# Retention, cross- and self-attention, then a top-two mixture-of-experts layer

A Trainium2 kernel in raw Bass, and a series of changes to it. Each change is traced through the code, then its result is given.

The first phase runs three attention kinds, `ret`, `cross` and `self`, over NG groups of four 128-row tiles each, with the rows held in `xs`. `attention()` walks slots `s`, and in each slot every engine's queue receives its share of several groups at different stages. `Count` objects give each stage one or more semaphores, and a wait such as `f_r(g - 4)` names the count that a given group must have reached. Routed rows are scattered into the DRAM tensor `buf`, small tables are computed, and `barrier()` closes the phase. `moe_phase` then loads blocks of 128 rows per expert, runs two matmuls with a Gelu between them, scatters the results into `ydst`, and combines, normalises and stores them in NS steps with rotating buffers.

## The inputs

The reference program's inputs, by name, type and shape:

~~~text
x: float32 [128, 64, 128]
ctx_1024: float32 [128, 64, 128]
L0_attn_Wq: float32 [128, 128]
L0_attn_bq: float32 [128]
L0_attn_Wk: float32 [128, 128]
L0_attn_bk: float32 [128]
L0_attn_Wv: float32 [128, 128]
L0_attn_bv: float32 [128]
L0_attn_Wg: float32 [128, 128]
L0_attn_bg: float32 [128]
L0_attn_Wo: float32 [128, 128]
L0_attn_bo: float32 [128]
L0_attn_gamma: float32 [128]
L0_attn_beta: float32 [128]
L0_xattn_wq_w: float32 [128, 128]
L0_xattn_wq_b: float32 [128]
L0_xattn_wk_w: float32 [128, 128]
L0_xattn_wk_b: float32 [128]
L0_xattn_wv_w: float32 [128, 128]
L0_xattn_wv_b: float32 [128]
L0_xattn_wo_w: float32 [128, 128]
L0_xattn_wo_b: float32 [128]
L0_ffn_w_qkv: float32 [128, 384]
L0_ffn_w_o: float32 [128, 128]
L0_ffn_g1: float32 [128]
L0_ffn_b1: float32 [128]
L0_ffn_wg: float32 [128, 8]
L0_ffn_w1: float32 [8, 128, 512]
L0_ffn_bb1: float32 [8, 512]
L0_ffn_w2: float32 [8, 512, 128]
L0_ffn_bb2: float32 [8, 128]
L0_ffn_g2: float32 [128]
L0_ffn_b2: float32 [128]
~~~

## The kernel

This version passes the check below. Parts that the changes do not touch are left out, as marked.

~~~python
from contextlib import ExitStack
import numpy as np
import concourse.bass as bass
from concourse import mybir
F32 = mybir.dt.float32
F16 = mybir.dt.float16
BF16 = mybir.dt.bfloat16
U32 = mybir.dt.uint32
ALU = mybir.AluOpType
ACT = mybir.ActivationFunctionType
AX_X = mybir.AxisListType.X
P = 128
S = 64
H = 16
DH = 8
GT = 4
GW = GT * P
EPS = 1e-5
SCALE = DH ** -0.5
E_N = 8
F_N = 512
FC = F_N // P
KINDS = ("ret", "cross", "self")
RW = P + 2
REGION = 66
SPARE = E_N - 1
TRASH = 2 * (E_N + SPARE) * P
COLS = ["a_bq", "a_bk", "a_bg", "a_gamma", "a_beta", "x_bq", "x_bk", "x_bv", "ones_row", "k_zero",
        *(f"slot{i}" for i in range(8))]
ROWS = ["a_bv", "a_bo", "x_bo", "g1", "b1", "g2", "b2"]
HEAD_ROWS = np.array([(8 * (p // 64) + p % 8) * DH + p // 8 % 8 for p in range(P)])
def shape_constants():
    ident = np.eye(P, dtype=np.float32)
    s = np.arange(P) % S
    diff = np.arange(S)[None, :] - s[:, None]
    decay = np.where(diff >= 0, np.power(np.float32(0.99), diff.astype(np.float32)), 0).astype(np.float32)
    decay = (decay * np.float32(SCALE)).astype(np.float32)
    mask_t = np.where(diff >= 0, 0, -1e30).astype(np.float32)
    mask_s = np.where(diff <= 0, 0, -1e30).astype(np.float32)
    ones_row = np.zeros(P, np.float32)
    ones_row[[6, 7, 70, 71]] = 1
    return ident, np.concatenate([decay, mask_t, mask_s], 1), ones_row
def routing_constants(tiles):
    f = np.float32
    p = np.arange(P)[:, None]
    ids = TRASH + 2 * (np.arange(tiles)[None] * P + p)
    pads = np.zeros((E_N + SPARE, P, RW), f)
    pads[:, :, P] = 2 * np.arange((E_N + SPARE) * P).reshape(-1, P)
    pads = pads.reshape(-1, RW)
    return {"const_ids": ids.astype(f), "const_tri": np.triu(np.ones((P, P), f), 1),
            "const_rev": (E_N - np.arange(E_N, dtype=f))[None], "const_steps": np.arange(tiles, dtype=f)[None] * P,
            "const_blocks": np.arange(2 * tiles + E_N, dtype=f)[None],
            "const_region": np.tile(np.arange(E_N, dtype=f) * REGION * P, 2 * GT)[None], "const_pads": pads,
            "const_rows": np.arange(1, 2 * tiles + E_N, dtype=f)[None] * P}
class Count:
    def __init__(self, sems, inc):
        self.sems, self.inc = sems, inc
    def of(self, i):
        return self.sems[i % len(self.sems)]
    def __call__(self, i):
        return self.sems[i % len(self.sems)], max(i // len(self.sems) + 1, 0) * self.inc
def build(nc, x, ctxt, wmats, cols, rows, const_ident, const_masks, const_ids, const_tri, const_rev, const_steps, const_blocks, const_region, const_pads, const_rows, wg, w1, bb1t, w2, bb2, out):
    T_N = x.shape[0] * x.shape[1]
    NT = T_N // P
    NG = NT // GT
# ... lines 66 to 68 left out
    def sb(name, shape, dt=F32):
        return in_ctx[-1].enter_context(nc.sbuf_tensor(name, shape, dt))
    def sems(name, n):
        return [ctx.enter_context(nc.semaphore(f"{name}{r}")) for r in range(n)]
    def count(name, inc=1, turns=1):
        return Count(sems(name, turns), inc)
# ... lines 75 to 81 left out
    MT = 4
    NS = NT // MT
    U = 2 * NT
    NBLK = U + E_N - 1
    WW = 2 * F_N + FC + P
    W1, W2, B1, B2 = 0, F_N, 2 * F_N, 2 * F_N + FC
    buf = nc.dram_tensor("block_rows", ((E_N * REGION + 1 + SPARE) * P, RW), F32).ap()
    ydst = nc.dram_tensor("expert_rows", (TRASH + 2 * T_N, P), F32).ap()
# ... lines 90 to 114 left out
    W = sb("W", [P, wmats.shape[0], P])
# ... lines 116 to 139 left out
    O = [sb(f"O{p}", [P, GT, P]) for p in range(2)]
    OT = [sb(f"OT{p}", [P, GW]) for p in range(2)]
# ... lines 142 to 144 left out
    bank = ctx.enter_context(nc.psum_tensor("bank", [P, 8, 512], F32))
    S_BANK, T_BANK, PV_BANK = 0, 2, 4
    bankA, bankB = bank[:, 6, :], bank[:, 7, :]
    x2 = nc.dram_tensor("x2_scratch", (T_N, P), F32).ap()
    s_w, s_fill, s_set, s_bar, s_choice = (ctx.enter_context(nc.semaphore(n)) for n in (
# ... lines 150 to 169 left out
    def barrier():
        for e in (pe, dve, act, sp):
            e.drain().then_inc(s_bar, 1)
        for e in (pe, dve, act, pool, sp):
            e.wait_ge(s_bar, 4)
    l_ident, l_first, l_col, l_row, l_masks, l_others = (ctx.enter_context(nc.semaphore(n)) for n in (
        "l_ident", "l_first", "l_col", "l_row", "l_masks", "l_others"))
    xg = xf.rearrange("(q t p) d -> q p t d", t=GT, p=P)
    FIRST = 3
    def sp_rows(q):
        sp.dma_start(xs[:, q * GT:(q + 1) * GT, 0:P], xg[q]).then_inc(l_x.of(q), 16)
    by_row = wmats.rearrange("w p n -> p w n")
    sp.dma_start(ident[:, :], const_ident).then_inc(l_ident, 16)
    sp_rows(0)
    sp.dma_start(W[:, 0:5, :], by_row[:, 0:5, :]).then_inc(l_first, 16)
    sp.dma_start(col[:, :], cols).then_inc(l_col, 16)
    sp.dma_start(masks_f[:, :], const_masks).then_inc(l_masks, 16)
# ... lines 187 to 192 left out
    for b in [*Qz, *Kst, *mx, *Vh]:
        letters = " ".join("abc"[:len(b.shape) - 1])
        flat = b.ap() if len(b.shape) == 2 else b[tuple([slice(None)] * len(b.shape))].rearrange(f"p {letters} -> p ({letters})")
        engine = (pool, dve)[settings % 2]
        engine.memset(flat, 1.0 if b in Vh else 0.0).then_inc(s_set, 1)
        settings += 1
    pool.memset(minus_half[:, :], -0.5).then_inc(s_set, 1)
# ... lines 200 to 208 left out
    for p in range(2):
        flat = Kst[p][:, :, :].rearrange("p j t -> p (j t)")
        dve.tensor_scalar(flat, flat, ones_k, None, ALU.add).then_inc(s_set, 1)
    dve.tensor_copy(ident16[:, :], ident[:, :]).then_inc(s_set, 1)
    dve.tensor_copy(identb[:, :], ident[:, :]).then_inc(s_set, 1)
    dve.tensor_copy(masks_b[:, :, :].rearrange("p m s -> p (m s)"), masks_f[:, S:]).then_inc(s_set, 1)
    settings += 5
# ... lines 216 to 221 left out
    CHOICE = 12
# ... lines 223 to 231 left out
                 for e_ in range(E_N))]
    def sp_mixture(j):
        if j < len(mixture):
            sp.dma_start(*mixture[j]).then_inc(s_w, 16)
        else:
            sp.dma_start(buf[(E_N * REGION + 1) * P:, :], const_pads[E_N * P:, :]).then_inc(s_fill, 16)
            sp.dma_start(buf[0:E_N * REGION * P, :].rearrange("(e r) w -> e r w", e=E_N)[:, 0:P, :],
                         const_pads[0:E_N * P, :].rearrange("(e p) w -> e p w", p=P)).then_inc(s_fill, 16)
    LS, LT = 5, 10
    GROUPS = 3 * NG
    TILES = GROUPS * GT
    END = TILES + 30
    def kind(g):
        return KINDS[g // NG]
    def column(name):
        return col[:, COLS.index(name):COLS.index(name) + 1]
    def brow(name):
        return row[:, ROWS.index(name), :].unsqueeze(1).broadcast_to([P, GT, P])
    def weights_of(g):
        w0 = {"ret": 0, "cross": 5, "self": 9}[kind(g)]
        return {n: W[:, w0 + j, :] for j, n in enumerate("QKVOG") if n != "G" or kind(g) == "ret"}
    def tiles_of(g):
        return xs[:, g % NG * GT:(g % NG + 1) * GT, 0:P]
    def group_rows(ap, g):
        return ap.rearrange("(q t p) d -> q p t d", t=GT, p=P)[g % NG]
    def upper(n):
        return P32[n % 2][:, :].bitcast(BF16)[:, 1::2]
    def softmaxed(g):
        return g - NG
    def routed(g):
        return g - 2 * NG
    def last(g):
        return 2 * NG <= g < GROUPS
    def begun(g):
        return 0 <= g < GROUPS
    def sp_load_context(g):
        sp.wait_ge(*f_cT(g - NG - 2))
        sp.dma_start(cg[g % 2][:, :, :], group_rows(ctxf, g)).then_inc(l_c.of(g - NG), 16)
    def sp_stack(g):
        sp.wait_ge(*f_T(GT * (g - 2) + GT - 1))
        sp.wait_ge(*f_ql(g))
        for i in range(2):
            for term, q in enumerate((qh, qh, ql)):
                sp.dma_start(Qz[g % 2][2 * term + i:P:8, i, :, :], q[g % 2][i:P:2, :]).then_inc(l_Q.of(g), 16)
        sp.wait_ge(*f_kl(g))
        for i in range(2):
            for term, k in enumerate((kh, kl, kh)):
                sp.dma_start(Kst[g % 2][2 * term + i:P:8, :, :], k[g % 2][i:P:2, :]).then_inc(l_K.of(g), 16)
    def sp_maxima(g):
        m = softmaxed(g)
        sp.wait_ge(*f_T(GT * (g - 2) + GT - 1))
        sp.wait_ge(*f_mTs(m))
        for i in range(2):
            sp.dma_start(Qz[g % 2][6 + i:P:64, i, :, :], mT[m % 2][8 * i:8 * i + 8, :]).then_inc(l_M.of(m), 16)
    def sp_store(g):
        if kind(g) == "cross":
            sp.wait_ge(*f_y(g))
            sp.dma_start(group_rows(x2, g), tiles_of(g)).then_inc(l_x2.of(g - NG), 16)
    def sp_slot(s):
        g, k = s // GT, s % GT
        if k == 0:
            if begun(g + 1) and kind(g + 1) == "cross":
                sp_load_context(g + 1)
        if k == 1 and begun(g - 2) and kind(g - 2) != "ret":
            sp_maxima(g - 2)
        if k == 1 and begun(g - 6):
            sp_store(g - 6)
        if k == 2 and begun(g - 1):
            if g == 1:
                sp.wait_ge(s_set, settings)
            sp_stack(g - 1)
        if k == 3 and FIRST <= g + FIRST < NG:
            sp_rows(g + FIRST)
        if NG <= s <= NG + len(mixture):
            sp_mixture(s - NG)
    def pe_scores(n):
        g, t, m = n // GT, n % GT, n - NG * GT
        if t == 0:
            pe.wait_ge(*f_qh(g))
            pe.wait_ge(*f_Kz(softmaxed(g)))
        pe.wait_ge(*f_max(m - 1))
        causal = kind(g) == "self"
        if causal:
            for r in range(2):
                pe.matmul(bank[:, S_BANK + r, :], identb[:, :], mask_s.unsqueeze(1).broadcast_to([P, 8, S]), start=True, stop=False)
        for b in range(2):
            at = t * P + b * S
            for r in range(2):
                i = pe.matmul(bank[64 * b:64 * b + 64, S_BANK + r, :], qh[g % 2][64 * r:64 * r + 64, at:at + S],
                              Kz[g % 2][64 * r:64 * r + 64, :, at:at + S], start=not causal, stop=True)
        i.then_inc(f_S.of(m), 1)
    def pe_weights(n):
        g, t = n // GT, n % GT
        if n == 0:
            pe.wait_ge(s_set, settings)
        if t == 0:
            pe.wait_ge(*l_Q(g))
            pe.wait_ge(*l_K(g))
            if kind(g) != "ret":
                pe.wait_ge(*l_M(softmaxed(g)))
        pe.wait_ge(*f_P(n - 1))
        causal = kind(g) == "self"
# ... lines 334 to 345 left out
    def pe_sums(n):
        g, t = n // GT, n % GT
        nv = 2 * DH if kind(g) == "ret" else 2 * DH + 1
        if t == 0:
            pe.wait_ge(*f_Vl(g))
        if t % 2 == 0:
            pe.wait_ge(*f_O(n // 2 - 1))
        pe.wait_ge(*f_Pl(n))
        up, lo = upper(n), Plo[n % 2]
        for c in range(8):
            cs = slice(c * P, (c + 1) * P)
            for b in range(2):
                rows_b = slice(64 * b, 64 * b + 64)
                at = (t % 2) * 256 + c * 32
# ... lines 360 to 364 left out
    def pe_turn(o, v):
        for t in range(GT):
            i = pe.transpose(o[:, t * P:(t + 1) * P], v[:, t, :], ident[:, :])
        return i
    def pe_first(g, k):
        w = weights_of(g)
        source = cT if kind(g) == "cross" else xT
        if k == 0:
# ... lines 373 to 375 left out
            else:
                pe.wait_ge(*f_y(g - NG))
            pe_turn(bankA, tiles_of(g)).then_inc(f_xT.of(g), 1)
        if k == 1:
            pe.wait_ge(*f_xTs(g))
            if g in (0, NG):
                pe.wait_ge(*((l_others, 32) if g else (l_first, 16)))
            if kind(g) == "ret":
                pe.matmul(bankA, w["G"], xT[g % 2][:, :], start=True, stop=True).then_inc(f_G.of(g), 1)
            if kind(g) == "cross":
                pe.wait_ge(*l_c(g - NG))
                pe_turn(bankA, cg[g % 2]).then_inc(f_cT.of(g - NG), 1)
        if k == 2:
# ... lines 389 to 392 left out
            if kind(g) == "self" and last(g - 6):
                pe.wait_ge(*f_lgs(routed(g - 6)))
            pe.matmul(bankA, w["K"], source[g % 2][:, :], start=True, stop=True).then_inc(f_K.of(g), 1)
        if k == 3:
            pe.wait_ge(*f_kl(g))
            pe.matmul(bankA, w["Q"], xT[g % 2][:, :], start=True, stop=True).then_inc(f_Q.of(g), 1)
    def pe_turn_rows(i):
        g = i + 2 * NG + 6
        if begun(g):
            pe.wait_ge(*f_xTs(g))
        else:
            pe.wait_ge(*f_ql(GROUPS - 1))
        pe.wait_ge(*f_lgs(i - 1))
        pe.wait_ge(*f_h(i))
        pe_turn(bankA, tiles_of(i)).then_inc(f_hT.of(i), 1)
    def pe_router(i):
        if i < NG:
# ... lines 410 to 423 left out
            for t in range(GT):
                j = pe.matmul(bankA[:, t * E_N:(t + 1) * E_N], cT[i % 2][:, t * P:(t + 1) * P], wg_sb[:, :], start=True, stop=True)
        j.then_inc(f_lg.of(i), 1)
    def pe_second(g, k):
        if k == 0 and begun(g - 2) and kind(g - 2) != "ret":
            m = softmaxed(g - 2)
            pe.wait_ge(*f_max(GT * m + GT - 1))
            if begun(g - 1):
                pe.wait_ge(*f_Vl(g - 1))
            pe.wait_ge(*f_mTs(m - 1))
            for t in range(GT):
                i = pe.matmul(bankB[0:32, t * P:(t + 1) * P], mx[m % 2][:, t, :], ident16[:, :], start=True, stop=True)
            i.then_inc(f_mT.of(m), 1)
        if k == 1 and begun(g - 4):
            if begun(g - 1):
                pe.wait_ge(*f_Vl(g - 1))
            else:
                pe.wait_ge(*f_r(g - 5))
            if begun(g - 2) and kind(g - 2) != "ret":
                pe.wait_ge(*f_mTs(softmaxed(g - 2)))
            if kind(g - 4) == "ret":
                pe.wait_ge(*f_On(g - 4))
            else:
                pe.wait_ge(*f_O(2 * (g - 4) + 1))
            pe_turn(bankB, O[g % 2]).then_inc(f_OT.of(g - 4), 1)
        if k == 2 and begun(g - 4):
            pe.wait_ge(*f_OTs(g - 4))
            if kind(g - 4) == "ret":
                pe.wait_ge(*f_OTg(g - 4))
            for t in range(GT):
                i = pe.matmul(bankB[:, t * P:(t + 1) * P], OT[g % 2][:, t * P:(t + 1) * P], weights_of(g - 4)["O"],
                              start=True, stop=True)
            i.then_inc(f_out.of(g - 4), 1)
        if k == 3 and begun(g):
            if begun(g - 1):
                pe.wait_ge(*f_Vl(g - 1))
            if begun(g - 2) and kind(g - 2) != "ret":
                pe.wait_ge(*f_mTs(softmaxed(g - 2)))
            if begun(g - 4):
                pe.wait_ge(*f_r(g - 4))
            source = cT if kind(g) == "cross" else xT
            for t in range(GT):
                i = pe.matmul(bankB[:, t * P:(t + 1) * P], source[g % 2][:, t * P:(t + 1) * P], weights_of(g)["V"],
                              start=True, stop=True)
            i.then_inc(f_V.of(g), 1)
# ... lines 469 to 488 left out
    def act_first(g, k):
        kd = kind(g)
        if k == 0:
            act.wait_ge(*f_V(g - 2))
            act.wait_ge(*f_Q(g - 2))
            act.wait_ge(*f_xT(g))
            act.copy(xT[g % 2][:, :], bankA).then_inc(f_xTs.of(g), 1)
        if k == 1 and kd == "ret":
# ... lines 497 to 514 left out
    def act_key_blocks(g, slots):
        m = softmaxed(g)
        if m >= 2:
            act.wait_ge(*f_S(GT * (m - 2) + GT - 1))
        act.wait_ge(*f_kh(g))
        for slot in slots:
            i = act.activation(Kz[g % 2][:, slot, :], kh[g % 2][:, :], ACT.Identity, scale=column(f"slot{slot}"))
        return i
# ... lines 523 to 534 left out
    def act_maxima(g):
        m = softmaxed(g)
        act.wait_ge(*l_M(m - 2))
        act.wait_ge(*f_mT(m))
        act.copy(mT[m % 2][:, :], bankB[0:32, :]).then_inc(f_mTs.of(m), 1)
    def act_turned(g):
        act.wait_ge(*f_out(g - 2))
        act.wait_ge(*f_OT(g))
        if kind(g) == "ret":
            act.activation(OT[g % 2][:, :], bankB, ACT.Identity, bias=column("a_beta"), scale=column("a_gamma")).then_inc(f_OTs.of(g), 1)
        else:
            act.activation(OT[g % 2][:, :], bankB, ACT.Identity,
                           bias=column("x_bv" if kind(g) == "cross" else "k_zero")).then_inc(f_OTs.of(g), 1)
    def act_turned_rows(i):
        act.wait_ge(*f_lg(i - 2))
        act.wait_ge(*f_hT(i))
        act.copy(cT[i % 2][:, :], bankA).then_inc(f_hTs.of(i), 1)
    def act_weights(n):
        act.wait_ge(*f_T(n))
        act.wait_ge(*f_PV(n - 2))
        act.activation(P32[n % 2][:, :], bank[:, T_BANK:T_BANK + 2, :].rearrange("p r n -> p (r n)"), ACT.Exp,
                       scale=SCALE).then_inc(f_P.of(n), 1)
    def act_normalise(j, g, v):
        act.wait_ge(*f_nm[j](g))
        for t in range(GT):
            i = act.activation(v[:, t, :], v[:, t, :], ACT.Identity, bias=nmr[j][g % 2][:, t, :], scale=rstd[j][g % 2][:, t, :])
        return i
    def act_slot(s):
# ... lines 563 to 575 left out
        if k == 2 and begun(g) and kind(g) != "ret":
            act_key_blocks(g, range(0, 4))
        if k == 3 and begun(g) and kind(g) != "ret":
            act_key_blocks(g, range(4, 8)).then_inc(f_Kz.of(softmaxed(g)), 1)
        if k == 0 and begun(g - 4) and kind(g - 4) == "ret":
            act_normalise(0, g - 4, O[g % 2]).then_inc(f_On.of(g - 4), 1)
        if k == 0 and begun(g - 6) and not last(g - 6):
            act_normalise(1, g - 6, tiles_of(g - 6)).then_inc(f_y.of(g - 6), 1)
        if k == 0 and last(g - 5):
            act_normalise(1, g - 5, tiles_of(g - 5)).then_inc(f_y.of(g - 5), 1)
    def pool_low(n):
        pool.wait_ge(*f_P(n))
        pool.wait_ge(*f_PV(n - 2))
        pool.tensor_tensor(Plo[n % 2][:, :], P32[n % 2][:, :], upper(n), ALU.subtract).then_inc(f_Pl.of(n), 1)
    def pool_rescale(j, g):
        p = g % 2
        pool.wait_ge(*(f_On, f_y)[j](g - 2))
        pool.wait_ge(*f_mv[j](g))
        pool.tensor_scalar(ve[j][p][:, :, 0], mv[j][p][:, :, 1], EPS, None, ALU.add).then_inc(f_ve[j].of(g), 1)
        pool.tensor_scalar(mv[j][p][:, :, 0], mv[j][p][:, :, 0], -1.0, None, ALU.mult)
        pool.wait_ge(*f_ve[j](g))
        pool.tensor_tensor(rstd[j][p][:, :, 0], ve[j][p][:, :, 0], minus_half[:, :], ALU.pow).then_inc(f_rs[j].of(g), 1)
        pool.wait_ge(*f_rs[j](g))
        pool.tensor_tensor(nmr[j][p][:, :, 0], mv[j][p][:, :, 0], rstd[j][p][:, :, 0], ALU.mult).then_inc(f_nm[j].of(g), 1)
    def pool_dispatch(i, t):
        pool.wait_ge(s_fill, 2 * 16)
        pool.wait_ge(*f_slots(i))
        for c in range(2):
            u = 2 * t + c
            pool.indirect_dma_start(buf[:, :], bass.IndirectOffsetOnAxis(slots[i % 2][:, u:u + 1], 0), xs[:, i * GT + t, :],
                                    None).then_inc(l_rows.of(i), 16)
    def pool_slot(s):
        g, k = s // GT, s % GT
        if k == 1 and begun(g) and kind(g) != "self":
            pool.wait_ge(*f_xT(g))
            pool.tensor_tensor(tiles_of(g), tiles_of(g), brow("a_bo" if kind(g) == "ret" else "x_bo"), ALU.add).then_inc(f_xb.of(g), 1)
        if k == 2 and begun(g - 4) and kind(g - 4) == "ret":
            pool.wait_ge(*f_OTs(g - 4))
            pool.tensor_tensor(OT[g % 2][:, :], OT[g % 2][:, :], gate[(g - 4) % 5][:, :], ALU.mult).then_inc(f_OTg.of(g - 4), 1)
        if k == 0 and last(g - 5):
            pool_rescale(1, g - 5)
        if 0 <= s - LT < TILES:
            pool_low(s - LT)
        if k == 3 and begun(g - 3) and kind(g - 3) == "ret":
            pool_rescale(0, g - 3)
        if k == 1 and begun(g - 5) and not last(g - 5):
            pool_rescale(1, g - 5)
        i = routed((s - 2) // GT - 7)
        if 0 <= i < NG:
            pool_dispatch(i, (s - 2) % GT)
    def dve_maxima(n):
        m = n - NG * GT
        dve.wait_ge(*f_mT(m // GT - 2))
        dve.wait_ge(*f_S(m))
        columns = mx[m // GT % 2][:, n % GT, 0:H].rearrange("p (i r j) -> p r j i", i=2, r=2)
        dve.tensor_reduce(columns, bank[:, S_BANK:S_BANK + 2, :].rearrange("p r (j i k) -> p r j i k", i=2, k=S),
                          AX_X, ALU.max, negate=True).then_inc(f_max.of(m), 1)
    def dve_low(g, ready, slots_free, low, high, bias, done):
        dve.wait_ge(*slots_free)
        dve.wait_ge(*ready(g))
        dve.scalar_tensor_tensor(out=low[g % 2][:, :], in0=bankA, scalar=column(bias), in1=high[g % 2][:, :],
                                 op0=ALU.add, op1=ALU.subtract).then_inc(done.of(g), 1)
    def dve_values(g):
        vh = Vh[g % 3][:, :, :, 0:2 * DH].rearrange("p t c e -> p (t c) e")
        v = bankB
        if kind(g) == "ret":
            dve.wait_ge(*f_V(g))
            dve.tensor_tensor(V32[:, :].rearrange("p (t d) -> p t d", d=P), bankB.rearrange("p (t d) -> p t d", d=P), brow("a_bv"),
                              ALU.add).then_inc(f_V32.of(g), 1)
            v = V32[:, :]
        dve.wait_ge(*f_Vh(g))
        dve.tensor_tensor(Vl[g % 3][:, :, :, :].rearrange("p t c e -> p (t c) e"), v.rearrange("p (c e) -> p c e", e=2 * DH),
                          vh, ALU.subtract).then_inc(f_Vl.of(g), 1)
    def dve_decayed(n):
        dve.wait_ge(*f_T(n))
        dve.wait_ge(*f_PV(n - 2))
        dve.tensor_tensor(P32[n % 2][:, :].rearrange("p (h k) -> p h k", k=S),
                          bank[:, T_BANK:T_BANK + 2, :].rearrange("p r (h k) -> p (r h) k", k=S),
                          decay.unsqueeze(1).broadcast_to([P, H, S]), ALU.mult).then_inc(f_P.of(n), 1)
    def dve_results(n):
        g, pair = n // GT, n // 2
# ... lines 657 to 676 left out
    def dve_scalars(j, g, v):
        p = g % 2
        dve.wait_ge(*f_nm[j](g - 2))
        for t in range(GT):
            i = dve.bn_stats(st[j][p][:, t, :], v[:, t, :])
        i.then_inc(f_st[j].of(g), 1)
        dve.wait_ge(*f_st[j](g))
        for t in range(GT):
            i = dve.bn_aggr(mv[j][p][:, t, :], st[j][p][:, t, :])
        i.then_inc(f_mv[j].of(g), 1)
    def dve_residual(g):
        dve.wait_ge(*f_out(g))
        if kind(g) == "self":
            dve.wait_ge(*l_x2(g - 2 * NG))
        else:
            dve.wait_ge(*f_xb(g))
        dve.tensor_tensor(tiles_of(g), bankB.rearrange("p (t d) -> p t d", d=P), tiles_of(g), ALU.add).then_inc(f_r.of(g), 1)
    def dve_affine(g):
        i = routed(g)
        dve.wait_ge(*f_y(g))
        dve.tensor_tensor(tiles_of(g), tiles_of(g), brow("g1"), ALU.mult).then_inc(f_hg.of(i), 1)
        dve.wait_ge(*f_hg(i))
        dve.tensor_tensor(tiles_of(g), tiles_of(g), brow("b1"), ALU.add).then_inc(f_h.of(i), 1)
    rev_b = rev[:, :].unsqueeze(1).broadcast_to([P, GT, E_N])
    def dve_routing_constants():
        dve.wait_ge(s_w, 16 * len(mixture))
        dve.tensor_copy(trib[:, :], tri[:, :]).then_inc(s_choice, 1)
        dve.tensor_copy(regionb[:, :], region[:, :]).then_inc(s_choice, 1)
        dve.tensor_copy(xs[:, :, P], ids[:, :]).then_inc(s_choice, 1)
# ... lines 706 to 745 left out
    def dve_slot(s):
# ... lines 747 to 764 left out
        if k == 1 and begun(g - 5) and not last(g - 5):
            dve.wait_ge(*f_r(g - 5))
            dve_scalars(1, g - 5, tiles_of(g - 5))
        if k == 3 and last(g - 4):
            dve.wait_ge(*f_r(g - 4))
            dve_scalars(1, g - 4, tiles_of(g - 4))
        if s == 2 * NG * GT:
# ... lines 772 to 782 left out
    s_table = ctx.enter_context(nc.semaphore("s_table"))
    s_table_pe = ctx.enter_context(nc.semaphore("s_table_pe"))
    def pe_tables():
        pe.wait_ge(s_choice, 3 + CHOICE * NG)
        pe.matmul(bank[0:E_N, 0, 0:1], chosen[NG % 2][:, 2 * GT, :], onesb[:, 0:1], start=True, stop=True).then_inc(s_table_pe, 1)
        pe.wait_ge(s_table, 3)
        pe.matmul(bank[0:E_N, 1, 0:1], tri[0:E_N, 0:E_N], n_blocks[:, :], start=True, stop=True).then_inc(s_table_pe, 1)
        pe.wait_ge(s_table, 7)
        pe.matmul(bank[:, 2, 0:NBLK], ones8[:, :], past[:, 0:NBLK], start=True, stop=True)
        pe.matmul(bank[0:1, 3, 0:NBLK], ones8[0:1, 0:1], rows_at[:, :], start=True, stop=False)
        pe.matmul(bank[0:1, 3, 0:NBLK], step[:, :], past[:, 0:NBLK], start=False, stop=False)
        pe.matmul(bank[0:1, 3, 0:NBLK], less[:, :], past[:, 1:], start=False, stop=True).then_inc(s_table_pe, 1)
    def dve_tables():
        dve.wait_ge(s_table_pe, 1)
        dve.tensor_copy(cnt[:, :], bank[0:E_N, 0, 0:1]).then_inc(s_table, 1)
        dve.wait_ge(s_table, 1)
        dve.tensor_scalar(fuller[:, :], steps128[0:E_N, :], cnt[:, :], None, ALU.is_lt).then_inc(s_table, 1)
        dve.wait_ge(s_table, 2)
        dve.tensor_reduce(n_blocks[:, :], fuller[:, :], AX_X, ALU.add).then_inc(s_table, 1)
        dve.wait_ge(s_table, 3)
        dve.scalar_tensor_tensor(out=less[:, :], in0=n_blocks[:, :], scalar=-float(P), in1=cnt[:, :], op0=ALU.mult,
                                 op1=ALU.add).then_inc(s_table, 1)
        dve.tensor_scalar(step[:, :], cnt[:, :], -1.0, float(REGION * P), ALU.mult, ALU.add).then_inc(s_table, 1)
        dve.wait_ge(s_table_pe, 2)
        dve.tensor_tensor(end_block[:, :], bank[0:E_N, 1, 0:1], n_blocks[:, :], ALU.add).then_inc(s_table, 1)
        dve.wait_ge(s_table, 6)
        dve.tensor_scalar(past[:, :], blocks_row[0:E_N, :], end_block[:, :], None, ALU.is_ge).then_inc(s_table, 1)
        dve.wait_ge(s_table_pe, 3)
        dve.tensor_copy(row_of[:, :], bank[0:1, 3, 0:NBLK]).then_inc(s_table, 1)
        dve.tensor_scalar(expert_of[:, :], bank[:, 2, 0:NBLK], float(E_N - 1), None, ALU.min).then_inc(s_table, 1)
        dve.tensor_scalar(code[:, :], bank[:, 2, 0:NBLK], -1.0, float(E_N), ALU.mult, ALU.add).then_inc(s_table, 1)
    def attention():
        for s in range(END):
            sp_slot(s)
            pe_slot(s)
            act_slot(s)
            pool_slot(s)
            dve_slot(s)
        for i in range(NG - 4, NG):
            sp.wait_ge(*l_x2(i))
        pe_tables()
        dve_tables()
        barrier()
    def moe_phase(x_src, dst):
# ... lines 827 to 833 left out
        wb = sb("wb", [P, NT])
        xrow = [sb(f"xrow{p}", [P, RW]) for p in range(4)]
        ix2 = [sb(f"ix2_{p}", [P, 1], U32) for p in range(4)]
        hTb = [sb(f"hTb{p}", [P, P]) for p in range(2)]
        we = [sb(f"we{p}", [P, WW]) for p in range(4)]
        G = [sb(f"G{p}", [P, FC, P]) for p in range(4)]
        yo = [sb(f"yo{p}", [P, P]) for p in range(2)]
        t1, t2, t3, res = ([sb(f"{n}_{p}", [P, MT, P]) for p in range(3)] for n in ("t1", "t2", "t3", "res"))
        mst = [sb(f"mst{p}", [P, 2 * MT, 6]) for p in range(2)]
        mmv = [sb(f"mmv{p}", [P, 2 * MT, 2]) for p in range(2)]
        mve, mrs, nmr_m = ([sb(f"{n}{p}", [P, 2 * MT]) for p in range(2)] for n in ("mve", "mrs", "nmr_m"))
        mh8 = sb("mh8", [P, 2 * MT])
        x_by_step = x_src.rearrange("(q t p) d -> q p t d", t=MT, p=P)
        o_by_step = dst.rearrange("(q t p) d -> q p t d", t=MT, p=P)
        s_dve, s_act = (ctx.enter_context(nc.semaphore(n)) for n in ("s_dve", "s_act"))
        def act_shares():
            act.wait_ge(s_dve, 1)
            act.activation(e12[:, :], d12[:, :], ACT.Exp).then_inc(s_act, 1)
        def dve_shares():
            dve.tensor_tensor(d12[:, :], m12[:, 1, :], m12[:, 0, :], ALU.subtract).then_inc(s_dve, 1)
            dve.wait_ge(s_act, 1)
            dve.tensor_scalar(s12[:, :], e12[:, :], 1.0, None, ALU.add).then_inc(s_dve, 1)
            dve.wait_ge(s_dve, 2)
            dve.reciprocal(wa[:, :], s12[:, :]).then_inc(s_dve, 1)
            dve.wait_ge(s_dve, 3)
            dve.tensor_tensor(wb[:, :], wa[:, :], e12[:, :], ALU.mult).then_inc(s_dve, 1)
            dve.wait_ge(s_dve, 4)
        dve_shares()
        act_shares()
        pool.memset(mh8[:, :], -0.5).then_inc(s_set, 1)
        pool.wait_ge(s_table, 10)
        sp.wait_ge(s_table, 10)
        for i in range(NG - 2, NG):
            sp.wait_ge(*l_rows(i))
        order = [*range(0, NBLK, 2), *range(1, NBLK, 2)]
        b_ld = count("b_ld", 16, 4)
        b_xT, b_xTs, b_we, b_z, b_g, b_y, b_ix, b_yo = (count(n_) for n_ in
                                                        ("b_xT", "b_xTs", "b_we", "b_z", "b_g", "b_y", "b_ix", "b_yo"))
        b_sc = count("b_sc", 16, 2)
        def sp_expert(s):
            sp.wait_ge(*b_xT(s - 4))
            sp.wait_ge(*b_ix(s - 4))
            first = sp.value_load(row_of[0:1, order[s]:order[s] + 1], min_val=0, max_val=(E_N * REGION + SPARE) * P)
            sp.dma_start(xrow[s % 4][:, :], buf[bass.ds(first, P), :]).then_inc(b_ld.of(s), 16)
        def pe_expert_turn(s):
            pe.wait_ge(*b_ld(s))
            pe.wait_ge(*b_xTs(s - 2))
            pe.transpose(bank[:, s % 2, 0:P], xrow[s % 4][:, 0:P], ident[:, :]).then_inc(b_xT.of(s), 1)
        def pe_expert_in(s):
            p, b = s % 2, s % 4
            pe.wait_ge(*b_xTs(s))
            pe.wait_ge(*b_we(s))
            pe.wait_ge(*b_g(s - 2))
            for c in range(FC):
                i = pe.matmul(bank[:, 2 + p, c * P:(c + 1) * P], we[b][:, W1 + c * P:W1 + (c + 1) * P],
                              hTb[p][:, :], start=True, stop=True)
            i.then_inc(b_z.of(s), 1)
        def pe_expert_out(s):
            p, b = s % 2, s % 4
            pe.wait_ge(*b_g(s))
            pe.wait_ge(*b_yo(s - 2))
            for c in range(FC):
                i = pe.matmul(bank[:, 4 + p, 0:P], G[b][:, c, :], we[b][:, W2 + c * P:W2 + (c + 1) * P],
                              start=c == 0, stop=c == FC - 1)
            i.then_inc(b_y.of(s), 1)
        def act_expert_turned(s):
            act.wait_ge(*b_z(s - 2))
            act.wait_ge(*b_xT(s))
            act.copy(hTb[s % 2][:, :], bank[:, s % 2, 0:P]).then_inc(b_xTs.of(s), 1)
        def act_expert(s):
            p, b = s % 2, s % 4
            act.wait_ge(*b_y(s - 4))
            act.wait_ge(*b_z(s))
            for c in range(FC):
                i = act.activation(G[b][:, c, :], bank[:, 2 + p, c * P:(c + 1) * P], ACT.Gelu_apprx_tanh,
                                   bias=we[b][:, B1 + c:B1 + c + 1])
            i.then_inc(b_g.of(s), 1)
        def dve_expert_weights(s):
            e = dve.value_load(expert_of[0:1, order[s]:order[s] + 1], min_val=0, max_val=E_N - 1)
            dve.wait_ge(*b_yo(s - 4))
            dve.wait_ge(*b_y(s - 4))
            dve.wait_ge(*b_g(s - 4))
            dve.tensor_copy(we[s % 4][:, :], wx[:, bass.ds(e, 1), :].rearrange("p o w -> p (o w)")).then_inc(b_we.of(s), 1)
        def dve_expert_out(s):
            p, b = s % 2, s % 4
            dve.wait_ge(*b_sc(s - 2))
            dve.wait_ge(*b_y(s))
            dve.tensor_tensor(yo[p][:, :], bank[:, 4 + p, 0:P], we[b][:, B2:B2 + P], ALU.add).then_inc(b_yo.of(s), 1)
        def pool_expert_rows(s):
            pool.wait_ge(*b_ld(s))
            pool.wait_ge(*b_sc(s - 4))
            pool.tensor_scalar(ix2[s % 4][:, :], xrow[s % 4][:, P + 1:P + 2], code[:, order[s]:order[s] + 1], xrow[s % 4][:, P:P + 1],
                               ALU.is_equal, ALU.add).then_inc(b_ix.of(s), 1)
        def pool_expert_out(s):
            pool.wait_ge(*b_ix(s))
            pool.wait_ge(*b_yo(s))
            pool.indirect_dma_start(ydst[:, :], bass.IndirectOffsetOnAxis(ix2[s % 4][:, :], 0), yo[s % 2][:, :],
                                    None).then_inc(b_sc.of(s), 16)
        x_ld = count("x_ld", 16, NS)
        x_b = count("x_b")
        def sp_x(q):
            sp.dma_start(x2b[:, q * MT:(q + 1) * MT, :], x_by_step[q]).then_inc(x_ld.of(q), 16)
        def pool_x(q):
            x_q = x2b[:, q * MT:(q + 1) * MT, :]
            pool.wait_ge(*x_ld(q))
            pool.tensor_tensor(x_q, x_q, brow("b2"), ALU.add).then_inc(x_b.of(q), 1)
        for s in range(NBLK + 3):
            if s % 8 == 0 and s // 8 < NS:
                sp_x(s // 8)
            if s % 8 == 6 and s // 8 < NS:
                pool_x(s // 8)
            if s >= 3:
                pe_expert_out(s - 3)
                dve_expert_out(s - 3)
                pool_expert_out(s - 3)
            if s < NBLK:
                sp_expert(s)
                pe_expert_turn(s)
                act_expert_turned(s)
                dve_expert_weights(s)
                pool_expert_rows(s)
            if 1 <= s <= NBLK:
                pe_expert_in(s - 1)
                act_expert(s - 1)
        for s in range(NBLK - 2, NBLK):
            sp.wait_ge(*b_sc(s))
        g_ld = count("g_ld", 16, 3)
        g_sto = count("g_sto", 16, 3)
        g_h, g_half, g_acc, g_st, g_mv, g_ve, g_pw, g_rs, g_t1, g_t2, g_t3, g_res = (count(f"g_{n_}") for n_ in (
            "h", "half", "acc", "st", "mv", "ve", "pw", "rs", "t1", "t2", "t3", "res"))
        y_by_step = ydst[TRASH:, :].rearrange("(q t p c) d -> q p t c d", t=MT, p=P, c=2)
        def acc(s):
            return bank[:, s % 4, :].rearrange("p (t d) -> p t d", d=P)
        def halves(q):
            return (0 if q < NS else MT), (2 * MT if q >= 3 else MT)
        def sp_combine_rows(s):
            sp.wait_ge(*g_acc(s - 3))
            sp.dma_start(y_t[s % 3][:, :, :, :], y_by_step[s]).then_inc(g_ld.of(s), 16)
        def sp_combine_store(s):
            sp.wait_ge(*g_res(s))
            sp.dma_start(o_by_step[s], res[s % 3][:, :, :]).then_inc(g_sto.of(s), 16)
        def pe_combine(s):
            if s == 0:
                pe.wait_ge(*b_yo(NBLK - 1))
            pe.wait_ge(*g_t1(s - 4))
            pe.matmul(acc(s), ident[:, :], xs[:, s * MT:(s + 1) * MT, 0:P], start=True, stop=True).then_inc(g_h.of(s), 1)
        def dve_mix(s):
            dve.wait_ge(*g_h(s))
            dve.wait_ge(*g_ld(s))
            for c, share, done in ((1, wa, g_half), (0, wb, g_acc)):
                for t in range(MT):
                    i = dve.scalar_tensor_tensor(out=acc(s)[:, t, :], in0=y_t[s % 3][:, t, c, :], scalar=share[:, s * MT + t:s * MT + t + 1],
                                                 in1=acc(s)[:, t, :], op0=ALU.mult, op1=ALU.add)
                i.then_inc(done.of(s), 1)
                dve.wait_ge(*done(s))
        def dve_moments(q):
            lo, hi = halves(q)
            dve.wait_ge(*g_rs(q - 2))
            if q >= 3:
                dve.wait_ge(*g_t3(q - 3))
            for u in range(lo, hi):
                v = acc(q) if u < MT else t3[q % 3]
                i = dve.bn_stats(mst[q % 2][:, u, :], v[:, u % MT, :])
            i.then_inc(g_st.of(q), 1)
            dve.wait_ge(*g_st(q))
            for u in range(lo, hi):
                i = dve.bn_aggr(mmv[q % 2][:, u, :], mst[q % 2][:, u, :])
            i.then_inc(g_mv.of(q), 1)
        def pool_rescale_last(q):
            lo, hi = halves(q)
            p = q % 2
            pool.wait_ge(*g_t1(min(q - 2, NS - 1)))
            pool.wait_ge(*g_res(q - 5))
            pool.wait_ge(*g_mv(q))
            pool.tensor_scalar(mve[p][:, lo:hi], mmv[p][:, lo:hi, 1], EPS, None, ALU.add).then_inc(g_ve.of(q), 1)
            pool.tensor_scalar(mmv[p][:, lo:hi, 0], mmv[p][:, lo:hi, 0], -1.0, None, ALU.mult)
            pool.wait_ge(*g_ve(q))
            pool.tensor_tensor(mrs[p][:, lo:hi], mve[p][:, lo:hi], mh8[:, lo:hi], ALU.pow).then_inc(g_pw.of(q), 1)
            pool.wait_ge(*g_pw(q))
            pool.tensor_tensor(nmr_m[p][:, lo:hi], mmv[p][:, lo:hi, 0], mrs[p][:, lo:hi], ALU.mult).then_inc(g_rs.of(q), 1)
        def pool_affine(s):
            pool.wait_ge(*g_t1(s))
            pool.tensor_tensor(t2[s % 3][:, :, :], t1[s % 3][:, :, :], brow("g2"), ALU.mult).then_inc(g_t2.of(s), 1)
            pool.wait_ge(*x_b(s))
            pool.wait_ge(*g_res(s - 3))
            pool.wait_ge(*g_t2(s))
            pool.tensor_tensor(t3[s % 3][:, :, :], t2[s % 3][:, :, :], x2b[:, s * MT:(s + 1) * MT, :], ALU.add).then_inc(g_t3.of(s), 1)
        def act_normed(q, j, o, v):
            for t in range(MT):
                u = j * MT + t
                i = act.activation(o[:, t, :], v[:, t, :], ACT.Identity, bias=nmr_m[q % 2][:, u:u + 1], scale=mrs[q % 2][:, u:u + 1])
            return i
        def act_first_norm(q):
            act.wait_ge(*g_t2(q - 3))
            act.wait_ge(*g_rs(q))
            act_normed(q, 0, t1[q % 3], acc(q)).then_inc(g_t1.of(q), 1)
        def act_last_norm(q):
            act.wait_ge(*g_sto(q - 6))
            act.wait_ge(*g_rs(q))
            act_normed(q, 1, res[q % 3], t3[q % 3]).then_inc(g_res.of(q - 3), 1)
        for q in range(2):
            sp_combine_rows(q)
        for q in range(NS + 3):
            if q + 2 < NS:
                sp_combine_rows(q + 2)
            if q < NS:
# ... lines 1040 to 1045 left out
                pool_rescale_last(q)
            if q < NS:
                act_first_norm(q)
            if q >= 3:
                act_last_norm(q)
                sp_combine_store(q - 3)
        for s in range(NS - 3, NS):
            sp.wait_ge(*g_sto(s))
    attention()
    moe_phase(x2, outf)
    return ctx
def lay_out(inputs):
    a = {k: np.asarray(v) for k, v in inputs.items()}
    A, X, N = (lambda n: a["L0_attn_" + n]), (lambda n: a["L0_xattn_" + n]), (lambda n: a["L0_ffn_" + n])
# ... lines 1060 to 1071 left out
def kernel(**inputs):
    import concourse.bacc as _bacc
    from concourse.bass_utils import run_bass_kernel_spmd as _run
    nc = _bacc.Bacc("TRN2", target_bir_lowering=False, num_devices=1)
    arrays = lay_out(inputs)
    args = {n: nc.dram_tensor(n, a.shape, mybir.dt.from_np(a.dtype), kind="ExternalInput").ap()
            for n, a in arrays.items()}
    out = nc.dram_tensor("out", arrays["x"].shape, F32, kind="ExternalOutput").ap()
    build(nc, **args, out=out)
    r = _run(nc, [arrays], core_ids=[0])
    return r.results[0]["out"]
~~~

## The check

Each version is built for the chip and then run in the instruction-level simulator with its race detector on. The run must end, and the outputs must be finite and agree with the reference within bounds. A version can fail by a data race (a PSUM bank conflict among them), a semaphore race, a deadlock, NaN or inf, wrong values, a read of memory that it has not written, or a refusal by the build. The simulator fills memory that was never written with NaN and refuses most reads of bytes that still belong to an earlier tile.

## Change 1, to the kernel above

~~~diff
--- before.py
+++ after.py
@@ -235,8 +235,8 @@
             sp.dma_start(*mixture[j]).then_inc(s_w, 16)
         else:
             sp.dma_start(buf[(E_N * REGION + 1) * P:, :], const_pads[E_N * P:, :]).then_inc(s_fill, 16)
-            sp.dma_start(buf[0:E_N * REGION * P, :].rearrange("(e r) w -> e r w", e=E_N)[:, 0:P, :],
-                         const_pads[0:E_N * P, :].rearrange("(e p) w -> e p w", p=P)).then_inc(s_fill, 16)
+        sp.dma_start(buf[0:E_N * REGION * P, :].rearrange("(e r) w -> e r w", e=E_N)[:, 0:P, :],
+                     const_pads[0:E_N * P, :].rearrange("(e p) w -> e p w", p=P)).then_inc(s_fill, 16)
     LS, LT = 5, 10
     GROUPS = 3 * NG
     TILES = GROUPS * GT
@@ -838,7 +838,8 @@
         we = [sb(f"we{p}", [P, WW]) for p in range(4)]
         G = [sb(f"G{p}", [P, FC, P]) for p in range(4)]
         yo = [sb(f"yo{p}", [P, P]) for p in range(2)]
-        t1, t2, t3, res = ([sb(f"{n}_{p}", [P, MT, P]) for p in range(3)] for n in ("t1", "t2", "t3", "res"))
+        t1 = [sb(f"t1_{p}", [P, MT, P]) for p in range(3)]
+        t2, t3, res = ([sb(f"{n}_{p}", [P, MT, P]) for p in range(2)] for n in ("t2", "t3", "res"))
         mst = [sb(f"mst{p}", [P, 2 * MT, 6]) for p in range(2)]
         mmv = [sb(f"mmv{p}", [P, 2 * MT, 2]) for p in range(2)]
         mve, mrs, nmr_m = ([sb(f"{n}{p}", [P, 2 * MT]) for p in range(2)] for n in ("mve", "mrs", "nmr_m"))
@@ -958,7 +959,7 @@
         for s in range(NBLK - 2, NBLK):
             sp.wait_ge(*b_sc(s))
         g_ld = count("g_ld", 16, 3)
-        g_sto = count("g_sto", 16, 3)
+        g_sto = count("g_sto", 16, 2)
         g_h, g_half, g_acc, g_st, g_mv, g_ve, g_pw, g_rs, g_t1, g_t2, g_t3, g_res = (count(f"g_{n_}") for n_ in (
             "h", "half", "acc", "st", "mv", "ve", "pw", "rs", "t1", "t2", "t3", "res"))
         y_by_step = ydst[TRASH:, :].rearrange("(q t p c) d -> q p t c d", t=MT, p=P, c=2)
@@ -971,7 +972,7 @@
             sp.dma_start(y_t[s % 3][:, :, :, :], y_by_step[s]).then_inc(g_ld.of(s), 16)
         def sp_combine_store(s):
             sp.wait_ge(*g_res(s))
-            sp.dma_start(o_by_step[s], res[s % 3][:, :, :]).then_inc(g_sto.of(s), 16)
+            sp.dma_start(o_by_step[s], res[s % 2][:, :, :]).then_inc(g_sto.of(s), 16)
         def pe_combine(s):
             if s == 0:
                 pe.wait_ge(*b_yo(NBLK - 1))
@@ -992,7 +993,7 @@
             if q >= 3:
                 dve.wait_ge(*g_t3(q - 3))
             for u in range(lo, hi):
-                v = acc(q) if u < MT else t3[q % 3]
+                v = acc(q) if u < MT else t3[(q - 3) % 2]
                 i = dve.bn_stats(mst[q % 2][:, u, :], v[:, u % MT, :])
             i.then_inc(g_st.of(q), 1)
             dve.wait_ge(*g_st(q))
@@ -1013,11 +1014,11 @@
             pool.tensor_tensor(nmr_m[p][:, lo:hi], mmv[p][:, lo:hi, 0], mrs[p][:, lo:hi], ALU.mult).then_inc(g_rs.of(q), 1)
         def pool_affine(s):
             pool.wait_ge(*g_t1(s))
-            pool.tensor_tensor(t2[s % 3][:, :, :], t1[s % 3][:, :, :], brow("g2"), ALU.mult).then_inc(g_t2.of(s), 1)
+            pool.tensor_tensor(t2[s % 2][:, :, :], t1[s % 3][:, :, :], brow("g2"), ALU.mult).then_inc(g_t2.of(s), 1)
             pool.wait_ge(*x_b(s))
-            pool.wait_ge(*g_res(s - 3))
+            pool.wait_ge(*g_res(s - 2))
             pool.wait_ge(*g_t2(s))
-            pool.tensor_tensor(t3[s % 3][:, :, :], t2[s % 3][:, :, :], x2b[:, s * MT:(s + 1) * MT, :], ALU.add).then_inc(g_t3.of(s), 1)
+            pool.tensor_tensor(t3[s % 2][:, :, :], t2[s % 2][:, :, :], x2b[:, s * MT:(s + 1) * MT, :], ALU.add).then_inc(g_t3.of(s), 1)
         def act_normed(q, j, o, v):
             for t in range(MT):
                 u = j * MT + t
@@ -1028,9 +1029,9 @@
             act.wait_ge(*g_rs(q))
             act_normed(q, 0, t1[q % 3], acc(q)).then_inc(g_t1.of(q), 1)
         def act_last_norm(q):
-            act.wait_ge(*g_sto(q - 6))
+            act.wait_ge(*g_sto(q - 5))
             act.wait_ge(*g_rs(q))
-            act_normed(q, 1, res[q % 3], t3[q % 3]).then_inc(g_res.of(q - 3), 1)
+            act_normed(q, 1, res[(q - 3) % 2], t3[(q - 3) % 2]).then_inc(g_res.of(q - 3), 1)
         for q in range(2):
             sp_combine_rows(q)
         for q in range(NS + 3):
@@ -1049,7 +1050,7 @@
             if q >= 3:
                 act_last_norm(q)
                 sp_combine_store(q - 3)
-        for s in range(NS - 3, NS):
+        for s in range(NS - 2, NS):
             sp.wait_ge(*g_sto(s))
     attention()
     moe_phase(x2, outf)
~~~

The change moves the `buf` region fill out of the `else` in `sp_mixture`, so every call issues it, and gives `t2`, `t3`, `res` and `g_sto` two turns instead of three. Two things are to be checked: whether `s_fill` reaching 32 in `pool_dispatch` means that every fill of `buf` has landed, and whether `g_res(s - 2)` and `g_sto(q - 5)` guard each reuse of `t3` and `res`.

`sp_slot` calls `sp_mixture(s - NG)` for `NG <= s <= NG + len(mixture)`. The region copy now stands outside the `else`, so the calls with j = 0 and j = 1 both send `const_pads[0:E_N * P, :]` to rows 0 to 127 of each of the eight regions of `buf`. Each adds 16 to `s_fill`, and SP waits on `s_fill` nowhere in `sp_slot`. The Trainium skill's DMA page says a later descriptor on one ring may finish its write before an earlier one. The second write is therefore unordered against the first: a data race at slot NG + 1.

Both copies carry equal bytes, so that pair alone would not harm a chip. A second fault is that two region fills meet `pool.wait_ge(s_fill, 2 * 16)` before the spare fill lands. `pool_dispatch` begins only at slot 8 * NG + 30, so the double write comes first.

`act_last_norm(s + 1)` raises `g_res(s - 2)` after `g_rs(s + 1)`, which follows the `bn_stats` reads of `t3`. `g_sto(q - 5)` names the last store from `res[(q - 3) % 2]`. Both reuses are guarded.

Verdict: it fails with a data race.

Result: the version failed with a data race.

~~~text
RaceCondition: Single-core race (core 0)
WRITE(block_rows) without proper synchronization with prior op WRITE(block_rows) that updates s_fill to 16, but this WRITE only waited on s_fill >= 0. Both are SDMA packets (numbered per (queue, engine) ring, over the whole run, in the order their producers registered them): prior is packets on HWDGE queue of SP (qSPDynamicHW) engines 0,1,2,3,4,5,6,7 (#51 on engine 0); current is packets on HWDGE queue of SP (qSPDynamicHW) engines 0,1,2,3,4,5,6,7 (#53 on engine 0): same ring (engine 0), but no packet from #51 up to (not including) #53 carries DMB or WB, and a bit on the later packet itself ord [cut]
[cut]
~~~

## Change 2, to the kernel above

~~~diff
--- before.py
+++ after.py
@@ -1028,9 +1028,9 @@
             act.wait_ge(*g_rs(q))
             act_normed(q, 0, t1[q % 3], acc(q)).then_inc(g_t1.of(q), 1)
         def act_last_norm(q):
-            act.wait_ge(*g_sto(q - 6))
+            act.wait_ge(*g_sto(q - 5))
             act.wait_ge(*g_rs(q))
-            act_normed(q, 1, res[q % 3], t3[q % 3]).then_inc(g_res.of(q - 3), 1)
+            act_normed(q, 1, res[(q - 3) % 2], t3[(q - 3) % 2]).then_inc(g_res.of(q - 3), 1)
         for q in range(2):
             sp_combine_rows(q)
         for q in range(NS + 3):
~~~

The change makes `act_last_norm` index `res` and `t3` by `(q - 3) % 2` and wait for `g_sto(q - 5)`. Two things are to be checked: whether the `t3` buffer that `act_last_norm` reads is the one that `pool_affine` wrote for that step, and whether the `res` buffer that it writes is the one that `sp_combine_store` sends out.

`pool_affine(s)` writes `t3[s % 3]`, and `act_last_norm(q)` with q = s + 3 now reads `t3[(q - 3) % 2]`, which is `t3[s % 2]`. Steps 0 and 1 give buffers 0 and 1 under both rules. At step 2 Pool fills `t3[2]` and `dve_moments(5)` takes its statistics from `t3[5 % 3]`, also `t3[2]`, but ACT normalises `t3[0]`. The buffer read is not the one written for the step.

`res` splits in the same way. `act_last_norm` now writes only `res[0]` and `res[1]`, while `sp_combine_store(s)` still sends `res[s % 3]`. At q = 5 ACT writes `res[0]` and raises `g_res` for step 2. That count lets `sp_combine_store(2)` pass its wait and read `res[2]`, a buffer of `moe_phase` that has never been filled, whose bytes are those of an earlier tile.

The check refuses that read when the store runs. At step 2 the wrong `t3` makes wrong numbers, which are compared after the run has ended, so the store of step 2 stops the version first. On a chip, step 2 of the output would receive leftover bytes.

Verdict: it reads memory that it has not written, or goes out of bounds.

Result: the version read memory that it had not written, or went out of bounds.

~~~text
RuntimeError: Attempt to read data for sbuf tensor res_2 (id: 157) accessed memory that's potentially conflicting with
  - P32_1 (line 70, 
~~~

## Change 3, to the kernel above

~~~diff
--- before.py
+++ after.py
@@ -861,7 +861,6 @@
         dve_shares()
         act_shares()
         pool.memset(mh8[:, :], -0.5).then_inc(s_set, 1)
-        pool.wait_ge(s_table, 10)
         sp.wait_ge(s_table, 10)
         for i in range(NG - 2, NG):
             sp.wait_ge(*l_rows(i))
~~~

The change removes Pool's wait for `s_table` to reach 10 at the start of the expert phase and keeps the one on `sp`. Two things are to be checked: whether Pool's read of `code` in `pool_expert_rows` is still ordered after the write in `dve_tables`, and whether `barrier()` and the remaining waits order Pool's other early accesses after the attention phase's use of the same bytes.

`dve_tables` raises `s_table` ten times, and the tenth increment is on the write of `code`. SP still runs `sp.wait_ge(s_table, 10)` before any `sp_expert(s)`, whose load into `xrow[s % 4]` adds 16 to `b_ld`. `pool_expert_rows(s)` starts with `pool.wait_ge(*b_ld(s))` and only then reads `code`. The write, the tenth count, SP's wait, the load and Pool's read form one chain, so the read stays ordered.

`attention()` calls `dve_tables()` and then `barrier()`. There PE, DVE, ACT and SP each attach one increment of `s_bar` to a drain, and Pool waits for all 4. The Trainium skill's PSUM page says a drain waits for its engine to go fully idle. DVE's drain follows the ten table instructions on DVE's queue, so their writes are finished when Pool leaves the barrier. Everything the deleted wait ordered is already ordered there.

`pool.memset(mh8[:, :], -0.5)` stood before the deleted line and keeps its order from the barrier. `pool_x(q)` waits for `x_ld(q)`, and the `ix2` writes follow `b_ld(s)`. No early access of Pool loses its ordering.

Verdict: it passes the check.

Result: the version passed the check.

## Change 4, on top of change 3

~~~diff
--- before.py
+++ after.py
@@ -837,7 +837,7 @@
         hTb = [sb(f"hTb{p}", [P, P]) for p in range(2)]
         we = [sb(f"we{p}", [P, WW]) for p in range(4)]
         G = [sb(f"G{p}", [P, FC, P]) for p in range(4)]
-        yo = [sb(f"yo{p}", [P, P]) for p in range(2)]
+        yo = [sb(f"yo{p}", [P, P]) for p in range(4)]
         t1, t2, t3, res = ([sb(f"{n}_{p}", [P, MT, P]) for p in range(3)] for n in ("t1", "t2", "t3", "res"))
         mst = [sb(f"mst{p}", [P, 2 * MT, 6]) for p in range(2)]
         mmv = [sb(f"mmv{p}", [P, 2 * MT, 2]) for p in range(2)]
@@ -915,32 +915,35 @@
             dve.tensor_copy(we[s % 4][:, :], wx[:, bass.ds(e, 1), :].rearrange("p o w -> p (o w)")).then_inc(b_we.of(s), 1)
         def dve_expert_out(s):
             p, b = s % 2, s % 4
-            dve.wait_ge(*b_sc(s - 2))
+            dve.wait_ge(*b_sc(s - 4))
             dve.wait_ge(*b_y(s))
-            dve.tensor_tensor(yo[p][:, :], bank[:, 4 + p, 0:P], we[b][:, B2:B2 + P], ALU.add).then_inc(b_yo.of(s), 1)
-        def pool_expert_rows(s):
-            pool.wait_ge(*b_ld(s))
-            pool.wait_ge(*b_sc(s - 4))
-            pool.tensor_scalar(ix2[s % 4][:, :], xrow[s % 4][:, P + 1:P + 2], code[:, order[s]:order[s] + 1], xrow[s % 4][:, P:P + 1],
+            dve.tensor_tensor(yo[b][:, :], bank[:, 4 + p, 0:P], we[b][:, B2:B2 + P], ALU.add).then_inc(b_yo.of(s), 1)
+        def dve_expert_rows(s):
+            dve.wait_ge(*b_ld(s))
+            dve.wait_ge(*b_sc(s - 4))
+            dve.tensor_scalar(ix2[s % 4][:, :], xrow[s % 4][:, P + 1:P + 2], code[:, order[s]:order[s] + 1], xrow[s % 4][:, P:P + 1],
                                ALU.is_equal, ALU.add).then_inc(b_ix.of(s), 1)
         def pool_expert_out(s):
             pool.wait_ge(*b_ix(s))
             pool.wait_ge(*b_yo(s))
-            pool.indirect_dma_start(ydst[:, :], bass.IndirectOffsetOnAxis(ix2[s % 4][:, :], 0), yo[s % 2][:, :],
+            pool.indirect_dma_start(ydst[:, :], bass.IndirectOffsetOnAxis(ix2[s % 4][:, :], 0), yo[s % 4][:, :],
                                     None).then_inc(b_sc.of(s), 16)
         x_ld = count("x_ld", 16, NS)
         x_b = count("x_b")
         def sp_x(q):
             sp.dma_start(x2b[:, q * MT:(q + 1) * MT, :], x_by_step[q]).then_inc(x_ld.of(q), 16)
-        def pool_x(q):
+        def dve_x(q):
             x_q = x2b[:, q * MT:(q + 1) * MT, :]
-            pool.wait_ge(*x_ld(q))
-            pool.tensor_tensor(x_q, x_q, brow("b2"), ALU.add).then_inc(x_b.of(q), 1)
+            dve.wait_ge(*x_ld(q))
+            dve.tensor_tensor(x_q, x_q, brow("b2"), ALU.add).then_inc(x_b.of(q), 1)
         for s in range(NBLK + 3):
             if s % 8 == 0 and s // 8 < NS:
                 sp_x(s // 8)
+            if s < NBLK:
+                dve_expert_weights(s)
+                dve_expert_rows(s)
             if s % 8 == 6 and s // 8 < NS:
-                pool_x(s // 8)
+                dve_x(s // 8)
             if s >= 3:
                 pe_expert_out(s - 3)
                 dve_expert_out(s - 3)
@@ -949,12 +952,10 @@
                 sp_expert(s)
                 pe_expert_turn(s)
                 act_expert_turned(s)
-                dve_expert_weights(s)
-                pool_expert_rows(s)
             if 1 <= s <= NBLK:
                 pe_expert_in(s - 1)
                 act_expert(s - 1)
-        for s in range(NBLK - 2, NBLK):
+        for s in range(NBLK - 4, NBLK):
             sp.wait_ge(*b_sc(s))
         g_ld = count("g_ld", 16, 3)
         g_sto = count("g_sto", 16, 3)
~~~

The change gives `yo` four buffers, loosens its reuse wait to `b_sc(s - 4)`, and moves the `ix2` computation and the `b2` addition from Pool to DVE, the `ix2` computation earlier in each step. Two things are to be checked: whether a wait on `b_sc`, with its two semaphores, proves that the named scatter has landed, and whether no DVE wait in the new order depends on later DVE work.

`b_sc` has two semaphores, so scatters s - 2 and s count on the same one. In the loop `dve_expert_rows(s)` waits for `b_sc(s - 4)` ahead of `dve_expert_out(s - 3)`, so scatter s - 2 cannot yet be issued and the count is unambiguous. That guard ends with s = NBLK - 1. The outputs NBLK - 3 to NBLK - 1 then wait, among the scatters, only for NBLK - 7 to NBLK - 5, already landed. Scatters NBLK - 4 to NBLK - 1 can all be in flight.

NBLK is 2 * NT + 7, so NBLK - 4 and NBLK - 2 share the odd semaphore, standing at 16 * (NT + 1). SP's first closing wait, `b_sc(NBLK - 4)`, asks for 16 * (NT + 2), which either scatter can supply. It does not prove that the named one landed: a semaphore race. A chip would not be harmed, since SP's last two waits ask for both full totals.

DVE's waits need no later DVE work: `b_yo(s - 4)` comes from the preceding iteration, `b_ld(s)` from a load needing `b_ix(s - 4)`, and `x_ld(q)` from SP. That order holds.

Verdict: it fails with a semaphore race.

Result: the version failed with a semaphore race.

~~~text
SemaphoreRace: SP (I-33640) waits for semaphore $212 b_sc1 >= 1056, which can be met by Pool (I-33262) (incremented it to 1024), Pool (I-33404) (incremented it to 1040), Pool (I-33546) (incremented it to 1056) and also by Pool (I-33262) (incremented it to 1024), Pool (I-33404) (incremented it to 1040), Pool (I-33622) (incremented it to 1072): on hardware the wait may pass after either.
~~~
